# Reordering of the prologue on ScalarE, TensorE and VectorE: second chunk's normalise and transpose moved earlier, remaining layer-norm statistics and scales regrouped over steps 0 and 1

A Trainium2 kernel in raw Bass, reviewed for correctness before it was run.

## The reference

~~~python
import numpy as np
import jax
import jax.numpy as jnp
def _softmax(x, axis=-1):
    return jax.nn.softmax(x, axis=axis)
def _gelu(x):
    return jax.nn.gelu(x, approximate=True)
def _silu(x):
    return jax.nn.silu(x)
def _sigmoid(x):
    return jax.nn.sigmoid(x)
def _layernorm(x, axis=-1, eps=1e-05):
    m = jnp.mean(x, axis=axis, keepdims=True)
    v = jnp.var(x, axis=axis, keepdims=True)
    return (x - m) / jnp.sqrt(v + eps)
def _scatter_add(tgt, idx, src, axis=0):
    return tgt.at[idx].add(src)
def _segment_sum(src, seg, n):
    return jax.ops.segment_sum(src, seg, n)
kernel_name = 'mk_seq_preln_d1_jaxref_r8_267e6a'
def setup_inputs(seed: int=0):
    np.random.seed(seed)
    _w = jnp.asarray
    def _L0_attn_setup():
        import jax, jax.numpy as jnp
        import numpy as np
        def _parallel_scan_affine(log_a, b):
            T = log_a.shape[1]
            la, bv = (log_a, b)
            stride = 1
            while stride < T:
                la_prev = jnp.roll(la, stride, axis=1).at[:, :stride, :].set(0.0)
                bv_prev = jnp.roll(bv, stride, axis=1).at[:, :stride, :].set(0.0)
                bv = jnp.exp(la) * bv_prev + bv
                la = la + la_prev
                stride *= 2
            return bv
        key = jax.random.key(seed)
        kx, kwz, kwh = jax.random.split(key, 3)
        B, T, D = (4, 512, 128)
        x = jax.random.normal(kx, (B, T, D), dtype=jnp.float32)
        Wz = jax.random.normal(kwz, (D, D), dtype=jnp.float32) * 0.02
        bz = jnp.zeros((D,), dtype=jnp.float32)
        Wh = jax.random.normal(kwh, (D, D), dtype=jnp.float32) * 0.02
        bh = jnp.zeros((D,), dtype=jnp.float32)
        return {'x': x, 'Wz': Wz, 'bz': bz, 'Wh': Wh, 'bh': bh}
    _L0_attn_in = _L0_attn_setup()
    def _L0_ffn_setup():
        import jax, jax.numpy as jnp
        import numpy as np
        from jax.scipy.linalg import expm
        B, S, D, E, K, NROT = (2, 256, 128, 8, 2, 3)
        DF = 4 * D
        EPS = 1e-05
        key = jax.random.key(seed)
        ks = jax.random.split(key, 8)
        s = lambda d: 1.0 / np.sqrt(d)
        return {'x': jax.random.normal(ks[0], (B, S, D), jnp.float32), 'ln_g': jnp.ones((D,), jnp.float32), 'ln_b': jnp.zeros((D,), jnp.float32), 'abel_w': jax.random.normal(ks[1], (D, D), jnp.float32) * s(D), 'abel_b': jnp.zeros((D,), jnp.float32), 'gate_w_moe': jax.random.normal(ks[2], (D, E), jnp.float32) * s(D), 'gate_b_moe': jnp.zeros((E,), jnp.float32), 'w1': jax.random.normal(ks[3], (E, D, DF), jnp.float32) * s(D), 'b1': jnp.zeros((E, DF), jnp.float32), 'w2': jax.random.normal(ks[4], (E, DF, D), jnp.float32) * s(DF), 'b2': jnp.zeros((E, D), jnp.float32), 'gens': jax.random.normal(ks[5], (NROT, D, D), jnp.float32) * 0.02, 'mix_w': jax.random.normal(ks[6], (2 * D, 1), jnp.float32) * s(2 * D), 'mix_b': jnp.zeros((1,), jnp.float32)}
    _L0_ffn_in = _L0_ffn_setup()
    _d = {'L0_attn_x': _L0_attn_in['x'], 'L0_attn_Wz': _L0_attn_in['Wz'], 'L0_attn_bz': _L0_attn_in['bz'], 'L0_attn_Wh': _L0_attn_in['Wh'], 'L0_attn_bh': _L0_attn_in['bh'], 'L0_ffn_ln_g': _L0_ffn_in['ln_g'], 'L0_ffn_ln_b': _L0_ffn_in['ln_b'], 'L0_ffn_abel_w': _L0_ffn_in['abel_w'], 'L0_ffn_abel_b': _L0_ffn_in['abel_b'], 'L0_ffn_gate_w_moe': _L0_ffn_in['gate_w_moe'], 'L0_ffn_gate_b_moe': _L0_ffn_in['gate_b_moe'], 'L0_ffn_w1': _L0_ffn_in['w1'], 'L0_ffn_b1': _L0_ffn_in['b1'], 'L0_ffn_w2': _L0_ffn_in['w2'], 'L0_ffn_b2': _L0_ffn_in['b2'], 'L0_ffn_gens': _L0_ffn_in['gens'], 'L0_ffn_mix_w': _L0_ffn_in['mix_w'], 'L0_ffn_mix_b': _L0_ffn_in['mix_b']}
    _x0 = _d['L0_attn_x']
    _d['L0_attn_x'] = jax.random.normal(jax.random.fold_in(jax.random.key(seed), 1), (32, 256, 128), dtype=_x0.dtype)
    del _x0
    return _d
def reference(L0_attn_x, L0_attn_Wz, L0_attn_bz, L0_attn_Wh, L0_attn_bh, L0_ffn_ln_g, L0_ffn_ln_b, L0_ffn_abel_w, L0_ffn_abel_b, L0_ffn_gate_w_moe, L0_ffn_gate_b_moe, L0_ffn_w1, L0_ffn_b1, L0_ffn_w2, L0_ffn_b2, L0_ffn_gens, L0_ffn_mix_w, L0_ffn_mix_b):
    def _L0_attn_ref(x, Wz, bz, Wh, bh):
        import jax, jax.numpy as jnp
        import numpy as np
        def _parallel_scan_affine(log_a, b):
            T = log_a.shape[1]
            la, bv = (log_a, b)
            stride = 1
            while stride < T:
                la_prev = jnp.roll(la, stride, axis=1).at[:, :stride, :].set(0.0)
                bv_prev = jnp.roll(bv, stride, axis=1).at[:, :stride, :].set(0.0)
                bv = jnp.exp(la) * bv_prev + bv
                la = la + la_prev
                stride *= 2
            return bv
        z = jax.nn.sigmoid(jnp.einsum('btd,ed->bte', x, Wz) + bz)
        h_tilde = jnp.einsum('btd,ed->bte', x, Wh) + bh
        log_a = jnp.log(1.0 - z + 1e-08)
        b = z * h_tilde
        h_out = _parallel_scan_affine(log_a, b)
        return h_out
    def _L0_ffn_ref(x, ln_g, ln_b, abel_w, abel_b, gate_w_moe, gate_b_moe, w1, b1, w2, b2, gens, mix_w, mix_b):
        import jax, jax.numpy as jnp
        import numpy as np
        from jax.scipy.linalg import expm
        B, S, D, E, K, NROT = (2, 256, 128, 8, 2, 3)
        DF = 4 * D
        EPS = 1e-05
        residual = x
        mu = jnp.mean(x, axis=-1, keepdims=True)
        var = jnp.mean((x - mu) ** 2, axis=-1, keepdims=True)
        xn = (x - mu) * jax.lax.rsqrt(var + EPS) * ln_g + ln_b
        abel = jax.nn.gelu(xn @ abel_w + abel_b, approximate=False)
        logits = xn @ gate_w_moe + gate_b_moe
        tw, ti = jax.lax.top_k(logits, K)
        tw = jax.nn.softmax(tw, axis=-1)
        onehot = (ti[..., None] == jnp.arange(E)).astype(tw.dtype)
        wdense = jnp.sum(tw[..., None] * onehot, axis=2)
        h = jax.nn.gelu(jnp.einsum('bsd,edf->besf', xn, w1) + b1[None, :, None, :], approximate=False)
        eo = jnp.einsum('besf,efd->besd', h, w2) + b2[None, :, None, :]
        moe = jnp.einsum('besd,bse->bsd', eo, wdense)
        rot = expm(gens[0])
        for i in range(1, NROT):
            rot = rot @ expm(gens[i])
        nonabel = moe @ rot
        combined = jnp.concatenate([abel, nonabel], axis=-1)
        g = jax.nn.sigmoid(combined @ mix_w + mix_b)
        return residual + abel * (1.0 - g) + nonabel * g
    x = L0_attn_x
    x = x + _L0_attn_ref(_layernorm(x, axis=-1), L0_attn_Wz, L0_attn_bz, L0_attn_Wh, L0_attn_bh)
    x = x + _L0_ffn_ref(_layernorm(x, axis=-1), L0_ffn_ln_g, L0_ffn_ln_b, L0_ffn_abel_w, L0_ffn_abel_b, L0_ffn_gate_w_moe, L0_ffn_gate_b_moe, L0_ffn_w1, L0_ffn_b1, L0_ffn_w2, L0_ffn_b2, L0_ffn_gens, L0_ffn_mix_w, L0_ffn_mix_b)
    return x
_drawn_inputs = setup_inputs
def setup_inputs(seed=0):
    import zlib
    import numpy as np
    out = dict(_drawn_inputs(seed))
    spreads = {'L0_attn_bz': (0.0, 0.656),
     'L0_attn_bh': (0.0, 0.1),
     'L0_ffn_ln_g': (1.0, 0.2),
     'L0_ffn_ln_b': (0.0, 0.1),
     'L0_ffn_abel_b': (0.0, 0.532),
     'L0_ffn_gate_b_moe': (0.0, 0.1),
     'L0_ffn_b1': (0.0, 0.499),
     'L0_ffn_b2': (0.0, 0.368)}
    factors = {'L0_attn_Wz': 2.692}
    for name, (base, spread) in spreads.items():
        noise = np.random.default_rng([zlib.crc32(name.encode()), seed]).standard_normal(out[name].shape)
        drawn = base * np.exp(spread * noise) if base else spread * noise
        out[name] = jnp.asarray(drawn.astype(out[name].dtype))
    for name, factor in factors.items():
        out[name] = (out[name] * factor).astype(out[name].dtype)
    return out
~~~

## The kernel before

This version passed the check below.

Parts that the change does not touch are left out, as marked.

~~~python
from contextlib import ExitStack
import concourse.bass as bass
from concourse import mybir
F32 = mybir.dt.float32
F16 = mybir.dt.float16
BF16 = mybir.dt.bfloat16
I32 = mybir.dt.int32
U32 = mybir.dt.uint32
ALU = mybir.AluOpType
ACT = mybir.ActivationFunctionType
AX = mybir.AxisListType
P = 128
EPS = 1e-5
A_GUARD = 1e-8
WSCALE = 256.0
MAGIC = float(0x5F3759DF)
def gru_moe_block(nc, x, wz, bz, wh, bh, ln_g, ln_b, abel_w, abel_b, gate_w, gate_b,
                  w1, b1, w2, b2, gens, mix_w, mix_b, out):
    B, T, D = x.shape
    E, _, DF = w1.shape
    NROT = gens.shape[0]
    assert D == P and T % P == 0 and DF % P == 0
    TOK = B * T
    NT = TOK // P
    CT = 4
    NCH = NT // CT
    CW = CT * P
    BPC = CW // T
    FB = DF // P
    NP = E * (E - 1) // 2
    HT = 2
    TS = HT * P
    REGION = TOK + TS
    SPARE = NP * REGION
    NS = TOK // TS + NP - 1
    ROW = P + 5
    W_LO, W_HI, SCALE_R, MEAN_R, TOKEN = P, P + 1, P + 2, P + 3, P + 4
    NX = 4
    RB = 4
    NG = -(-NS // RB)
    XT = NT // NX
    SQUARINGS = NCH - 2 * RB
    assert NS + RB <= P and TOK % TS == 0 and NCH % RB == 0
    assert SQUARINGS == E and SQUARINGS % 2 == 0 and E % RB == 0
    PAIRS = [(a, b) for a in range(E) for b in range(a + 1, E)]
    x_tiles = x.rearrange("b t d -> (b t) d").rearrange("(n p) d -> p n d", p=P)
    out_rows = out.rearrange("b t d -> (b t) d")
    slots = nc.dram_tensor("slots", [SPARE + TS, ROW], F32).ap()
    ctx = ExitStack()
    with ctx:
        def sb(name, shape, dt=F32):
            return ctx.enter_context(nc.sbuf_tensor(name, shape, dt))
        def sem(name):
            return ctx.enter_context(nc.semaphore(name))
        bank = [ctx.enter_context(nc.psum_tensor(f"bank{i}", [P, 512], F32)) for i in range(8)]
# ... lines 56 to 67 left out
        guard_c = sb("guard_c", [P, 1])
        tok_no = sb("tok_no", [P, NT])
        row_sel = sb("row_sel", [2, 2])
        zero_row = sb("zero_row", [P, HT, ROW])
        x_all = sb("x_all", [P, NT, P])
        wz_n = sb("wz_n", [P, P])
        wh_n = sb("wh_n", [P, P])
# ... lines 75 to 112 left out
        RG = NROT * P
# ... lines 114 to 119 left out
        rot = sb("rot", [P, P])
        st0 = sb("st0", [P, NT, 6])
        mv0 = sb("mv0", [P, NT, 2])
        nw0 = sb("nw0", [P, 4, NT])
        shift0 = sb("shift0", [P, NT])
        xn = [sb(f"xn{i}", [P, CT, P]) for i in range(2)]
        x_t = sb("x_t", [P, CW])
# ... lines 127 to 175 left out
        def in_x(blocks):
            k = placed[0]
            placed[0] += blocks
            assert placed[0] <= NT
            return x_all[:, k:k + blocks, :]
        h_f = [in_x(FB * HT).rearrange("p (f s) d -> p f (s d)", f=FB) for k in range(2)]
# ... lines 182 to 192 left out
        w2_in = sem("w2_in")
        x_in = [sem(f"x_in{i}") for i in range(NX)]
        spare_in = sem("spare_in")
        consts = sem("consts")
# ... lines 197 to 281 left out
        def after(eng, s, n):
            if not isinstance(n, int) or n > 0:
                eng.wait_ge(s, n)
        def wait_apart(eng, *waits):
# ... lines 286 to 298 left out
        def load_experts(eng, table, group):
            table.clear()
            _, v = nc.values_load_multi_w_load_instructions(
                plan_e[:, bass.ds(group, 1), :].rearrange("p a n -> p (a n)"), engines=[eng], min_val=0, max_val=E - 1,
                skip_runtime_bounds_check_because="the plan's experts come from lo_tab and hi_tab")
            for k in range(-1, RB):
                table[k] = (v[k + 1], v[k + 2 + RB])
        def known(j, n):
            return j if isinstance(j, int) else None
        NEWTON = 11
        def rsqrt(dve, tab, s, base_count, first_src_done):
# ... lines 310 to 321 left out
            for _ in range(3):
# ... lines 323 to 327 left out
                link(nc.vector.scalar_tensor_tensor(y, u, 1.5, y, ALU.add, ALU.mult))
            assert n[0] == NEWTON
        STAT_FIRST = 2 + 1 + NEWTON + 1
        STAT_ALL = STAT_FIRST + 2 * (NX - 1) + 1 + NEWTON + 1
        BIAS = 9
        NEWTON1 = NEWTON + 2
        ROUTE = 11
        CONSTS = 21 + 2 * NP
        ACT_PREP = 9
        PE_PREP = 7
        DVE_PREP = 11
        PLAN = 15
        @block.sync
        def _(sp):
# ... lines 342 to 345 left out
            def load_x(c):
                sp.dma_start(x_all[:, c * XT:(c + 1) * XT, :], x_tiles[:, c * XT:(c + 1) * XT, :]).then_inc(x_in[c], 16)
            load_x(0)
            for dst, src in (
# ... lines 350 to 357 left out
            ):
                sp.dma_start(dst, src).then_inc(small_in, 16)
            for c in range(1, NX):
                load_x(c)
            sp.dma_start(w1_n[:], w1.rearrange("e d f -> d e f")).then_inc(w1_in, 16)
# ... lines 363 to 379 left out
            def step(j, half, par, quarter, slot):
                jj = known(j, 0)
                if jj is not None and jj >= NS:
                    return
                at = sp.value_load(plan_row[:, bass.ds(j, 1)], min_val=0, max_val=SPARE)
# ... lines 385 to 390 left out
        def _(pool):
# ... lines 392 to 420 left out
            done(pool.iota(part_no[:], pattern=[[0, 1]], base=0, channel_multiplier=1, **exact))
            done(pool.iota(tok_no[:], pattern=[[P, NT]], base=0, channel_multiplier=1, **exact))
            for k, (a, b) in enumerate(PAIRS):
                done(pool.memset(lo_tab[:, k:k + 1], float(a)))
                done(pool.memset(hi_tab[:, k:k + 1], float(b)))
            assert n[0] == CONSTS
            def step(i, half, par, quarter, slot):
                ii = known(i, 0)
# ... lines 429 to 471 left out
        def _(act):
            n = [0]
            def done(ins):
                n[0] += 1
                ins.then_inc(prep_act, 1)
            act.wait_ge(attn_in, 64)
            done(act.activation(nbz[:], bz_c[:], ACT.Gelu))
            act.wait_ge(prep_act, 1)
            done(act.mul(nbz[:], bz_c[:], -0.5))
            act.wait_ge(prep_pe, 1)
            done(act.copy(wzh_t[:].rearrange("p a b -> p (a b)"), bank[0][:, 0:2 * P]))
            act.wait_ge(prep_pe, 2)
            done(act.copy(a_1t, bank[1][:, 0:RG]))
            act.wait_ge(prep_pe, 3)
            done(act.copy(a_2, bank[1][:, 0:RG]))
            done(act.copy(a_2t, bank[2][:, 0:RG]))
            act.wait_ge(prep_pe, 4)
            done(act.copy(a_3, bank[3][:, 0:RG]))
            done(act.mul(a_4t, bank[4][:, 0:RG], 1.0 / 24.0))
            def normalize(i, par):
                after(act, xt_psum, i - 1)
                for t in range(CT):
                    c = i * CT + t
                    ins = act.activation(xn[par][:, t, :], x_all[:, bass.ds(c, 1), :].rearrange("p a d -> p (a d)"),
                                         ACT.Identity, bias=shift0[:, bass.ds(c, 1)], scale=nw0[:, 1, bass.ds(c, 1)])
                ins.then_inc(xn_ready, 1)
            def turned(i):
                act.wait_ge(xt_psum, i + 1)
                after(act, v_psum, i)
                act.copy(x_t[:], bank[0][:]).then_inc(xt_ready, 1)
            def projected(i):
                act.wait_ge(u_psum, i + 1)
                act.activation(tneg[:], bank[1][:], ACT.Tanh, bias=nbz[:], scale=-0.5).then_inc(tneg_ready, 1)
                act.wait_ge(v_psum, i + 1)
                after(act, bneg_done, i)
                act.activation(hcand[:], bank[2][:], ACT.Identity, bias=bh_c[:]).then_inc(hcand_ready, 1)
                act.wait_ge(tneg_ready, i + 1)
                act.activation(omz[:], tneg[:], ACT.Identity, bias=half_c[:], scale=0.5).then_inc(omz_done, 1)
            def decay(i, par):
                act.wait_ge(omz_done, i + 1)
                after(act, scan_done, i - 1)
                act.activation(acoef[par][:], omz[:], ACT.Identity, bias=guard_c[:]).then_inc(acoef_ready, 1)
            act.wait_ge(stat0, STAT_FIRST)
            act.wait_ge(consts, CONSTS)
            normalize(0, 0)
            turned(0)
            projected(0)
            decay(0, 0)
            normalize(1, 1)
            act.wait_ge(prep_pe, 5)
            act.copy(em[0][:], bank[5][:, 0:RG]).then_inc(sq_copied, 1)
            act.wait_ge(prep_pe, 6)
            done(act.copy(gb_all[:], bank[7][:, 0:E]))
            assert n[0] == ACT_PREP
            act.wait_ge(prep_pe, PE_PREP)
            act.copy(emt[0][:], bank[7][:, 0:RG]).then_inc(sq_copied, 1)
            turned(1)
            def step(i, half, par, quarter, slot):
                ii = known(i, 0)
                if ii is None or ii < NCH - 1:
                    projected(i + 1)
                if ii == XT // CT - 2:
                    act.wait_ge(stat0, STAT_ALL)
                if ii is None or ii < NCH - 2:
                    normalize(i + 2, par)
                if ii is None or ii < NCH - 1:
                    decay(i + 1, 1 - par)
                if ii == RB - 1:
                    act.wait_ge(w1_in, 16)
                    act.wait_ge(prep_dve, 9)
                if ii is None or ii >= 2:
                    act.wait_ge(gap_ready, i - 1)
                    after(act, pos_ready, i - 2)
                    act.activation(th[:], gaps[:], ACT.Tanh).then_inc(th_ready, 1)
                if ii is None or 1 <= ii <= NCH:
                    act.wait_ge(y2t_psum, i)
                    after(act, lg_psum, i - 1)
                    act.copy(y2_t[:], bank[4][:]).then_inc(y2t_ready, 1)
                if ii is None or ii < NCH:
                    act.wait_ge(h_psum, i + 1)
                    after(act, x1_ready, i)
                    act.copy(h_row[:], bank[3][:]).then_inc(h_copied, 1)
                if ii is None or ii < NCH - 2:
                    turned(i + 2)
                if ii is None:
                    act.wait_ge(sq_psum, i - RB + 1)
                    act.copy(em[1 - par][:], bank[5][:, 0:RG]).then_inc(sq_copied, 1)
                    act.copy(emt[1 - par][:], bank[7][:, 0:RG]).then_inc(sq_copied, 1)
                    ex = bass.ds(i - RB, 1)
                    act.wait_ge(x1_ready, i)
                    act.activation(w1_s[par], w1_n[:, ex, :].rearrange("p a n -> p (a n)"), ACT.Identity,
                                   scale=g256[:, 0:1]).then_inc(w1_s_done, 1)
                    act.wait_ge(w1_s_done, i - RB + 1)
                    act.copy(w1_hi[:, ex, :].rearrange("p a n -> p (a n)"), w1_s[par]).then_inc(w1_hi_done, 1)
                if ii == NCH - RB:
                    act.wait_ge(f_psum, 1)
                    act.copy(b1_t[:], bank[5][:, 384:384 + E * FB])
                    for k in range(2):
                        act.copy(b2_t[:, :, k], bank[5][:, 448:448 + E])
                    act.copy(f_s[:].rearrange("p a b -> p (a b)"), bank[5][:, 0:2 * P]).then_inc(f_copied, 1)
                if ii == NCH - RB + 1:
                    act.wait_ge(rot_psum, 1)
# ... lines 574 to 599 left out
            def tile(j, half, par, quarter, slot):
                jj = known(j, 0)
                if slot == 0 and (jj is None or jj < NS):
                    load_experts(mybir.EngineType.Activation, experts, quarter)
                def up(k):
# ... lines 605 to 642 left out
        def _(pe):
            n = [0]
            def done(ins):
                n[0] += 1
                ins.then_inc(prep_pe, 1)
            def mm(o, lhs, rhs, start=True, stop=True):
                return pe.matmul(o, lhs, rhs, start=start, stop=stop)
            def g(t, k):
                return t[:, k * P:(k + 1) * P]
            pe.wait_ge(consts, CONSTS)
            pe.wait_ge(attn_in, 64)
            pe.transpose(bank[0][:, 0:P], wz_n[:], ident[:])
            done(pe.transpose(bank[0][:, P:2 * P], wh_n[:], ident[:]))
            pe.wait_ge(prep_dve, 1)
            for k in range(NROT):
                ins = pe.transpose(g(bank[1], k), g(a_1, k), ident[:])
            done(ins)
            pe.wait_ge(prep_act, 4)
            for k in range(NROT):
                mm(g(bank[1], k), g(a_1t, k), g(a_1, k))
                ins = mm(g(bank[2], k), g(a_1, k), g(a_1t, k))
            done(ins)
            pe.wait_ge(prep_act, 6)
            for k in range(NROT):
                mm(g(bank[3], k), g(a_1t, k), g(a_2, k))
                ins = mm(g(bank[4], k), g(a_2, k), g(a_2t, k))
            done(ins)
            def turn(i, par):
                pe.wait_ge(xn_ready, i + 1)
                after(pe, xt_ready, i)
                for t in range(CT):
                    ins = pe.transpose(g(bank[0], t), xn[par][:, t, :], ident[:])
                ins.then_inc(xt_psum, 1)
            def project(i):
                pe.wait_ge(xt_ready, i + 1)
                after(pe, tneg_ready, i)
                mm(bank[1][:], wzh_t[:, 0, :], x_t[:]).then_inc(u_psum, 1)
                after(pe, hcand_ready, i)
                mm(bank[2][:], wzh_t[:, 1, :], x_t[:]).then_inc(v_psum, 1)
            turn(0, 0)
            project(0)
            pe.wait_ge(prep_act, 8)
            pe.wait_ge(prep_dve, 6)
            for k in range(NROT):
                mm(g(bank[5], k), g(a_4t, k), g(q_s, k), stop=False)
                ins = mm(g(bank[5], k), ident[:], g(p_s, k), start=False)
            done(ins)
            pe.wait_ge(small_in, 16 * 11)
            pe.wait_ge(prep_dve, 8)
            mm(bank[7][:, 0:E], beta_all[:], gw_n[:], stop=False)
            done(mm(bank[7][:, 0:E], ones_f[:], gb_r[:], start=False))
            pe.wait_ge(sq_copied, 1)
            pe.wait_ge(prep_act, ACT_PREP)
            for k in range(NROT):
                ins = pe.transpose(g(bank[7], k), g(em[0], k), ident[:])
            done(ins)
            assert n[0] == PE_PREP
            turn(1, 1)
            def w2_turn(ex):
                for f in range(FB):
                    ins = pe.transpose(g(bank[(3, 0)[ex % 2]], f), w2_n[:, ex * FB + f, :], ident[:])
                ins.then_inc(w2t_psum, 1)
            def squaring(par):
                e, et = em[par], emt[par]
                for k in range(NROT):
                    mm(g(bank[5], k), g(et, k), g(e, k), stop=False)
                    mm(g(bank[5], k), ident2[:], g(e, k), start=False)
                    mm(g(bank[7], k), g(e, k), g(et, k), stop=False)
                    ins = mm(g(bank[7], k), ident2[:], g(et, k), start=False)
                ins.then_inc(sq_psum, 1)
            def first_two():
                e, et = em[SQUARINGS % 2], emt[SQUARINGS % 2]
                mm(g(bank[5], 0), g(et, 0), g(e, 1), stop=False)
                mm(g(bank[5], 0), ident[:], g(e, 0), start=False, stop=False)
                mm(g(bank[5], 0), ident[:], g(e, 1), start=False)
                mm(g(bank[5], 1), g(e, 1), g(et, 0), stop=False)
                mm(g(bank[5], 1), ident[:], g(et, 0), start=False, stop=False)
                mm(g(bank[5], 1), ident[:], g(et, 1), start=False).then_inc(f_psum, 1)
            def rotation():
                e = em[SQUARINGS % 2]
                mm(g(bank[5], 2), f_s[:, 1, :], g(e, 2), stop=False)
                mm(g(bank[5], 2), ident[:], f_s[:, 0, :], start=False, stop=False)
                mm(g(bank[5], 2), ident[:], g(e, 2), start=False, stop=False)
                mm(g(bank[5], 2), ident[:], ident[:], start=False).then_inc(rot_psum, 1)
            def step(i, half, par, quarter, slot):
                ii = known(i, 0)
                a = ii is None or ii < NCH
                b = ii is None or 1 <= ii <= NCH
                c = ii is None or ii >= 2
                if ii is None or ii < NCH - 1:
                    project(i + 1)
                if ii is None:
                    pe.wait_ge(sq_copied, 2 * (i - RB + 1))
                    squaring(par)
                if ii == NCH - RB:
                    pe.wait_ge(sq_copied, 2 * (SQUARINGS + 1))
                    pe.transpose(bank[5][:, 384:384 + E * FB], b1_n[:], ident[0:E * FB, 0:E * FB])
                    pe.transpose(bank[5][:, 448:448 + E], b2_n[:], ident[0:E, 0:E])
                    first_two()
                if ii == NCH - RB + 1:
                    pe.wait_ge(f_copied, 1)
                    rotation()
                if ii is not None and NCH - RB <= ii < NCH:
                    pe.wait_ge(w1_in, 16)
                    k = ii - (NCH - RB)
# ... lines 748 to 788 left out
                if ii is None or ii < NCH - 2:
                    turn(i + 2, par)
                if b:
                    pe.wait_ge(y2t_ready, i)
# ... lines 793 to 823 left out
            def tile(j, half, par, quarter, slot):
                jj = known(j, 0)
                if slot == 0:
                    load_experts(mybir.EngineType.PE, experts, quarter)
                def turn(j, slot, n):
                    pe.wait_ge(row_in[slot], 16 * n)
                    after(pe, xlo_ready, j)
# ... lines 831 to 847 left out
                def down(k):
# ... lines 849 to 851 left out
                    for f in range(FB):
                        at = bass.ds(e * FB + f, 1)
                        hi, lo = (w[:, at, :].rearrange("p a n -> p (a n)") for w in (w2_hi, w2_lo))
                        for h in range(HT):
                            o, part_h = g(bank[5 + k], h), slice(h * P, (h + 1) * P)
                            mm(o, h_hi[k][1 - par][:, f, part_h], hi, start=(f == 0 and h == 0), stop=False)
                            mm(o, h_hi[k][1 - par][:, f, part_h], lo, start=False, stop=False)
                            mm(o, h_lo[k][1 - par][:, f, part_h], hi, start=False, stop=False)
# ... lines 860 to 864 left out
                if jj == 0:
                    turn(0, 0, 1)
                if here:
                    up(0)
# ... lines 869 to 881 left out
                if jj is None or jj < NS - 1:
                    turn(j + 1, (slot + 1) % RB, quarter + (slot + 1) // RB + 1)
                if here:
                    up(1)
# ... lines 886 to 889 left out
        def _(dve):
# ... lines 891 to 905 left out
            def stat(ins):
                m[0] += 1
                ins.then_inc(stat0, 1)
            def stats(c):
                dve.wait_ge(x_in[c], 16)
                for t in range(c * XT, (c + 1) * XT):
                    ins = nc.vector.bn_stats(st0[:, t, :], x_all[:, t, :])
                stat(ins)
                dve.wait_ge(stat0, m[0])
                for t in range(c * XT, (c + 1) * XT):
                    ins = nc.vector.bn_aggr(mv0[:, t, :], st0[:, t, :])
                stat(ins)
            def scales(first, last):
                at = slice(first, last)
                dve.wait_ge(stat0, m[0])
                stat(nc.vector.tensor_scalar(nw0[:, 0, at], mv0[:, at, 1], EPS, None, ALU.add))
                base_count = m[0]
                rsqrt(dve, nw0[:, :, at], stat0, base_count, lambda: dve.wait_ge(stat0, base_count))
                m[0] += NEWTON
                dve.wait_ge(stat0, m[0])
                stat(nc.vector.scalar_tensor_tensor(shift0[:, at], mv0[:, at, 0], -1.0, nw0[:, 1, at], ALU.mult, ALU.mult))
            stats(0)
            scales(0, XT)
            assert m[0] == STAT_FIRST
            dve.wait_ge(prep_act, 8)
            dve.wait_ge(consts, CONSTS)
            def g3(t):
                return t.rearrange("p (g d) -> p g d", g=NROT)
            id3 = ident[:].rearrange("p (a d) -> p a d", a=1).broadcast_to([P, NROT, P])
            done(nc.vector.scalar_tensor_tensor(p_s, a_2, 0.5, a_1, ALU.mult, ALU.add))
            done(nc.vector.scalar_tensor_tensor(g3(q_s), g3(a_1), 1.0 / 5, id3, ALU.mult, ALU.add))
            dve.wait_ge(prep_dve, 3)
            done(nc.vector.scalar_tensor_tensor(p_s, a_3, 1.0 / 6, p_s, ALU.mult, ALU.add))
            done(nc.vector.scalar_tensor_tensor(q_s, a_2, 1.0 / 30, q_s, ALU.mult, ALU.add))
            dve.wait_ge(prep_dve, 5)
            done(nc.vector.scalar_tensor_tensor(q_s, a_3, 1.0 / 210, q_s, ALU.mult, ALU.add))
            dve.wait_ge(small_in, 16 * 11)
            done(nc.vector.tensor_scalar(gw[:], gw_n[:], g_c[:, 0:1], None, ALU.mult))
            done(nc.vector.tensor_copy(beta_all[:], beta_c[:, 0:1].broadcast_to([P, P])))
            done(nc.vector.tensor_scalar(g256[:], g_c[:], WSCALE, None, ALU.mult))
            dve.wait_ge(prep_dve, 9)
            done(nc.vector.tensor_scalar(aw_hi[:], aw_n[:], g256[:, 0:1], None, ALU.mult))
            stats(1)
            dve.wait_ge(prep_dve, 10)
            done(nc.vector.scalar_tensor_tensor(aw_lo[:], aw_n[:], g256[:, 0:1], aw_hi[:], ALU.mult, ALU.subtract))
            assert n[0] == DVE_PREP
            def scan_input(i):
                dve.wait_ge(omz_done, i + 1)
                dve.wait_ge(hcand_ready, i + 1)
                nc.vector.scalar_tensor_tensor(bneg[:], omz[:], 1.0, hcand[:], ALU.subtract, ALU.mult).then_inc(bneg_done, 1)
            scan_input(0)
            def step(i, half, par, quarter, slot):
                ii = known(i, 0)
                a = ii is None or ii < NCH
                b = ii is None or 1 <= ii <= NCH
                c = ii is None or ii >= 2
                rb, rc = rows[(slot - 1) % RB], rows[(slot - 2) % RB]
                n1, r1 = (i - 1) * NEWTON1, (i - 2) * ROUTE
                v, y, t, u = (nw1[:, k, :] for k in range(4))
                if c:
                    if ii == 2:
                        dve.wait_ge(prep_act, ACT_PREP)
                    dve.wait_ge(lg_psum, i - 1)
                    nc.vector.tensor_tensor(lg[:], bank[6][:, 0:CT * E].rearrange("p (t e) -> p t e", t=CT),
                                            gb_all[:].rearrange("p (a e) -> p a e", a=1).broadcast_to([P, CT, E]),
                                            ALU.add).then_inc(lg_copied, 1)
                    wait_apart(dve, (lg_copied, i - 1))
                    for k in range(CT):
                        ins = nc.vector.max(mx[:, k, :], lg[:, k, :])
                    ins.then_inc(route, 1)
                    wait_apart(dve, (route, r1 + 1))
                    for k in range(CT):
                        ins = nc.vector.max_index(mi[:, k, :], mx[:, k, :], lg[:, k, :])
                    ins.then_inc(route, 1)
                    nc.vector.tensor_tensor(gap[:], mx[:, :, 0], mx[:, :, 1], ALU.subtract).then_inc(route, 1)
                if b:
                    dve.wait_ge(x1_ready, i)
                    for k in range(CT):
                        ins = nc.vector.bn_stats(st1[:, k, :], x1[:, k, :])
                    ins.then_inc(st1_done, 1)
                if c:
                    dve.wait_ge(route, r1 + 3)
                    nc.vector.tensor_copy(idx[:], mi[:, :, 0:2]).then_inc(route, 1)
                if b:
                    wait_apart(dve, (st1_done, i))
                    for k in range(CT):
                        ins = nc.vector.bn_aggr(mv1[:, k, :], st1[:, k, :])
                    ins.then_inc(mv1_done, 1)
                if c:
                    dve.wait_ge(route, r1 + 4)
                    nc.vector.tensor_tensor(elo[:], idx[:, :, 0], idx[:, :, 1], ALU.min).then_inc(route, 1)
                    nc.vector.tensor_tensor(sgn[:], idx[:, :, 0], idx[:, :, 1], ALU.is_lt).then_inc(route, 1)
                    nc.vector.tensor_tensor(ehi[:], idx[:, :, 0], idx[:, :, 1], ALU.max).then_inc(route, 1)
                if b:
                    dve.wait_ge(mv1_done, i)
                    nc.vector.tensor_scalar(nw1[:, 0, 0:CT], mv1[:, :, 1], EPS, None, ALU.add).then_inc(newton, 1)
                    nc.vector.tensor_scalar(nw1[:, 0, CT:2 * CT], mv1[:, :, 1], 1.0 + EPS, EPS * EPS,
                                            ALU.mult, ALU.add).then_inc(newton, 1)
                if c:
                    dve.wait_ge(route, r1 + 7)
                    nc.vector.scalar_tensor_tensor(gaps[:], sgn[:], -0.5, gap[:], ALU.add, ALU.mult).then_inc(gap_ready, 1)
                    nc.vector.tensor_scalar(pr1[:], elo[:], -0.5, (2 * E - 3) / 2, ALU.mult, ALU.add).then_inc(route, 1)
                if b:
                    dve.wait_ge(newton, n1 + 2)
                    nc.vector.tensor_scalar(t.bitcast(I32), v.bitcast(I32), 1, None, ALU.logical_shift_right)\
# ... lines 1011 to 1027 left out
                    nc.vector.scalar_tensor_tensor(u, t, -0.5, v, ALU.mult, ALU.mult).then_inc(newton, 1)
                def newton_end(k):
                    dve.wait_ge(newton, n1 + 6 + 3 * k)
                    nc.vector.scalar_tensor_tensor(y, u, 1.5, y, ALU.add, ALU.mult).then_inc(newton, 1)
                def one_hot():
                    dve.wait_ge(route, r1 + 10)
                    nc.vector.tensor_tensor(
                        hot[:], pair_no[:].rearrange("p (a n) -> p a n", a=1).broadcast_to([P, CT, NP]),
                        pair[:].rearrange("p (t a) -> p t a", a=1).broadcast_to([P, CT, NP]), ALU.is_equal).then_inc(hot_ready, 1)
                def hot_sum():
                    dve.wait_ge(hot_ready, i - 1)
                    nc.vector.tensor_reduce(hsum[:], hot[:].rearrange("p t n -> p n t"), AX.X, ALU.add).then_inc(route, 1)
                if b:
                    newton_step(0, one_hot if c else None)
                elif c:
                    one_hot()
                if c:
                    hot_sum()
                if b:
                    newton_end(0)
                    newton_step(1)
                if b:
                    newton_end(1)
                if b:
                    newton_step(2)
                    after(dve, scattered[(slot - 1) % RB], 16 * CT * (quarter if slot else quarter - 1))
                    nc.vector.tensor_copy(rb[:, :, MEAN_R], mv1[:, :, 0])
                    nc.vector.tensor_copy(rb[:, :, TOKEN], tok_no[:, bass.ds((i - 1) * CT, CT)])
                    newton_end(2)
                if b:
                    dve.wait_ge(newton, n1 + NEWTON1)
                    for k in range(CT):
                        ins = nc.vector.tensor_scalar(rb[:, k, 0:P], x1[:, k, :], mv1[:, k, 0:1],
                                                      nw1[:, 1, CT + k:CT + k + 1], ALU.subtract, ALU.mult)
                    ins.then_inc(y2_ready, 1)
                    nc.vector.tensor_tensor(sy[:], nw1[:, 0, CT:2 * CT], nw1[:, 1, CT:2 * CT], ALU.mult).then_inc(sy_done, 1)
                if a:
                    dve.wait_ge(bneg_done, i + 1)
                    dve.wait_ge(acoef_ready, i + 1)
                    after(dve, h_psum, i - 1)
                    for k in range(BPC):
                        at = slice(k * T, (k + 1) * T)
                        ins = nc.vector.tensor_tensor_scan(hseq[par][:, at], acoef[par][:, at], bneg[:, at], 0.0,
                                                           ALU.mult, ALU.subtract)
                    ins.then_inc(scan_done, 1)
                if ii is not None and ii < NX - 2:
                    stats(ii + 2)
                    if ii == NX - 3:
                        scales(XT, NT)
                        assert m[0] == STAT_ALL
                if b:
                    dve.wait_ge(sy_done, i)
                    nc.vector.scalar_tensor_tensor(rb[:, :, SCALE_R], nw1[:, 1, 0:CT], 1.0, sy[:], ALU.add, ALU.mult)
                if c:
                    dve.wait_ge(rank_psum, i - 1)
                    nc.vector.tensor_tensor(rsel[:].rearrange("p t n -> p (t n)"), hot[:].rearrange("p t n -> p (t n)"),
                                            bank[6][:, P:P + CT * NP], ALU.mult).then_inc(rank_done, 1)
                    dve.wait_ge(route, r1 + 11)
                    nc.vector.tensor_tensor(carry[:], carry[:], hsum[:], ALU.add).then_inc(carry_ready, 1)
                    dve.wait_ge(th_ready, i - 1)
                    nc.vector.tensor_scalar(rc[:, :, W_LO], th[:], 0.5 / WSCALE, 0.5 / WSCALE, ALU.mult, ALU.add)
                    nc.vector.tensor_scalar(rc[:, :, W_HI], th[:], -0.5 / WSCALE, 0.5 / WSCALE, ALU.mult, ALU.add)
                    dve.wait_ge(rank_done, i - 1)
                    nc.vector.tensor_reduce(rank[:], rsel[:], AX.X, ALU.add).then_inc(rank_sum, 1)
                    dve.wait_ge(rank_sum, i - 1)
                    nc.vector.scalar_tensor_tensor(pos[(slot - 2) % RB][:], pair[:], float(REGION), rank[:],
                                                   ALU.mult, ALU.add).then_inc(pos_ready, 1)
                if ii is None or ii < NCH - 1:
                    scan_input(i + 1)
                if ii == NCH:
                    dve.wait_ge(bt_psum, 1)
                    dve.wait_ge(f_copied, 1)
                    nc.vector.tensor_tensor(b1_s[:], bank[7][:, 128:128 + E * FB], b1_t[:], ALU.add).then_inc(bias_step, 1)
                    dve.wait_ge(bias_copied, 1)
                    rows_split(ab_hl[:], ab_h[:], ab_l[:], ab_s[:], 1)
            walk(dve, step, NCH, RB)
            k = [0]
            def link(ins):
                k[0] += 1
                ins.then_inc(plan_step, 1)
                dve.wait_ge(plan_step, k[0])
            counts = bank[7][:, 0:NP]
            dve.wait_ge(counts_psum, 1)
            nc.vector.tensor_tensor(pad_at[:], pad_base[0:1, :], bank[7][0:1, 0:NP], ALU.add).then_inc(pads_ready, 1)
            tiles, upto, first, at_or_after, tmp, ones_np = (pl[:, q, :] for q in range(6))
            p_no, p_first, used, within = pc[:, 0:1], pc[:, 1:2], pc[:, 2:3], pc[:, 3:4]
            link(nc.vector.tensor_scalar(cnt_i[:, 0, :], counts, float(TS - 1), None, ALU.add))
            link(nc.vector.tensor_scalar(cnt_i[:, 1, :], cnt_i[:, 0, :], TS.bit_length() - 1, None, ALU.logical_shift_right))
            link(nc.vector.tensor_scalar(tiles, cnt_i[:, 1, :], 1.0, None, ALU.max))
            link(nc.vector.tensor_tensor_scan(upto, ones_np, tiles, 0.0, ALU.mult, ALU.add))
            link(nc.vector.tensor_tensor(first, upto, tiles, ALU.subtract))
            link(nc.vector.tensor_scalar(at_or_after, first, part_no[:, 0:1], None, ALU.is_le))
            nc.vector.tensor_reduce(p_no, at_or_after, AX.X, ALU.add)
            link(nc.vector.tensor_tensor(tmp, at_or_after, first, ALU.mult))
            link(nc.vector.tensor_reduce(p_first, tmp, AX.X, ALU.max))
# ... lines 1123 to 1133 left out
            link(nc.vector.tensor_scalar(plan_f[:, 2:3], within, float(SPARE), None, ALU.add))
            assert k[0] == PLAN
            dve.wait_ge(plan_psum, 1)
            W = RB + 1
# ... lines 1138 to 1209 left out
NAMES = ["L0_attn_x", "L0_attn_Wz", "L0_attn_bz", "L0_attn_Wh", "L0_attn_bh", "L0_ffn_ln_g", "L0_ffn_ln_b",
         "L0_ffn_abel_w", "L0_ffn_abel_b", "L0_ffn_gate_w_moe", "L0_ffn_gate_b_moe", "L0_ffn_w1", "L0_ffn_b1",
         "L0_ffn_w2", "L0_ffn_b2", "L0_ffn_gens", "L0_ffn_mix_w", "L0_ffn_mix_b"]
def kernel(**inputs):
# ... lines 1214 to 1218 left out
    for name in NAMES:
        a = np.ascontiguousarray(inputs[name])
        arrays[f"in_{name}"] = a
        args.append(nc.dram_tensor(f"in_{name}", a.shape, mybir.dt.from_np(a.dtype), kind="ExternalInput").ap())
    shape = inputs["L0_attn_x"].shape
    args.append(nc.dram_tensor("result", shape, F32, kind="ExternalOutput").ap())
# ... lines 1225 to 1228 left out
~~~

## The change

The change shortens the start of the pipelined attention phase. ScalarE normalises chunk 1 before the decay of chunk 0, and chunk 1 is transposed and copied into `x_t` before the rest of the matrix-exponential preparation, so that step 0 finds its projection input ready. VectorE takes the statistics of the last two input loads together at the end of step 0. It computes their scales at the start of step 1, well before ScalarE needs them in step 2.

~~~diff
--- before.py
+++ after.py
@@ -515,18 +515,18 @@
             act.wait_ge(consts, CONSTS)
             normalize(0, 0)
             turned(0)
             projected(0)
+            normalize(1, 1)
             decay(0, 0)
-            normalize(1, 1)
+            turned(1)
             act.wait_ge(prep_pe, 5)
             act.copy(em[0][:], bank[5][:, 0:RG]).then_inc(sq_copied, 1)
             act.wait_ge(prep_pe, 6)
             done(act.copy(gb_all[:], bank[7][:, 0:E]))
             assert n[0] == ACT_PREP
             act.wait_ge(prep_pe, PE_PREP)
             act.copy(emt[0][:], bank[7][:, 0:RG]).then_inc(sq_copied, 1)
-            turned(1)
             def step(i, half, par, quarter, slot):
                 ii = known(i, 0)
                 if ii is None or ii < NCH - 1:
                     projected(i + 1)
@@ -686,8 +686,9 @@
             for k in range(NROT):
                 mm(g(bank[5], k), g(a_4t, k), g(q_s, k), stop=False)
                 ins = mm(g(bank[5], k), ident[:], g(p_s, k), start=False)
             done(ins)
+            turn(1, 1)
             pe.wait_ge(small_in, 16 * 11)
             pe.wait_ge(prep_dve, 8)
             mm(bank[7][:, 0:E], beta_all[:], gw_n[:], stop=False)
             done(mm(bank[7][:, 0:E], ones_f[:], gb_r[:], start=False))
@@ -696,9 +697,8 @@
             for k in range(NROT):
                 ins = pe.transpose(g(bank[7], k), g(em[0], k), ident[:])
             done(ins)
             assert n[0] == PE_PREP
-            turn(1, 1)
             def w2_turn(ex):
                 for f in range(FB):
                     ins = pe.transpose(g(bank[(3, 0)[ex % 2]], f), w2_n[:, ex * FB + f, :], ident[:])
                 ins.then_inc(w2t_psum, 1)
@@ -961,8 +961,11 @@
                 c = ii is None or ii >= 2
                 rb, rc = rows[(slot - 1) % RB], rows[(slot - 2) % RB]
                 n1, r1 = (i - 1) * NEWTON1, (i - 2) * ROUTE
                 v, y, t, u = (nw1[:, k, :] for k in range(4))
+                if ii == 1:
+                    scales(XT, NT)
+                    assert m[0] == STAT_ALL
                 if c:
                     if ii == 2:
                         dve.wait_ge(prep_act, ACT_PREP)
                     dve.wait_ge(lg_psum, i - 1)
@@ -1069,13 +1072,11 @@
                         at = slice(k * T, (k + 1) * T)
                         ins = nc.vector.tensor_tensor_scan(hseq[par][:, at], acoef[par][:, at], bneg[:, at], 0.0,
                                                            ALU.mult, ALU.subtract)
                     ins.then_inc(scan_done, 1)
-                if ii is not None and ii < NX - 2:
-                    stats(ii + 2)
-                    if ii == NX - 3:
-                        scales(XT, NT)
-                        assert m[0] == STAT_ALL
+                if ii == 0:
+                    for load in range(2, NX):
+                        stats(load)
                 if b:
                     dve.wait_ge(sy_done, i)
                     nc.vector.scalar_tensor_tensor(rb[:, :, SCALE_R], nw1[:, 1, 0:CT], 1.0, sy[:], ALU.add, ALU.mult)
                 if c:
~~~

## The check

The check is the build for the chip, then a run in the instruction-level simulator with its race detector on. The run must end, and the outputs must be finite and agree with the reference within bounds. The ways it can end:

A. it passes
B. a data race: two accesses to the same memory (SBUF, PSUM or DRAM) that nothing orders, a PSUM bank conflict among them
C. a semaphore race: a wait that different increments can meet, or an increment or clear that is not ordered with a wait and can change what the wait sees
D. deadlock or hang: instructions wait on each other for ever, whether the build finds the cycle, the simulator stops, or the run times out
E. NaN or inf turns up in an output or on the way
F. wrong values: finite, but they differ from the reference by more than the check allows
G. a read of memory that was never written or still holds another tile's data, or an access out of bounds
H. the build refuses the kernel: no space, an operand or instruction that the hardware rules do not allow, or a check of the builder such as low-precision accumulation
I. the chip stops the program with an error

## The review, before the run

Sizes: TOK = 8192, NT = 64, CT = 4, NCH = 16, NX = 4, XT = 16. Chunks 0 to 3 use the first load's scales. Chunk 4 is the first to need the others.

**Deadlock in the prologue (highest risk).**
- ScalarE now runs normalize(0), turned(0), projected(0), normalize(1), decay(0), turned(1), then the waits on `prep_pe` 5, 6 and 7.
- TensorE runs turn(0), project(0), the fifth `done`, turn(1), the sixth, then the seventh.
- TensorE's fifth stage needs `prep_act` 8, which ScalarE reaches before normalize(0). It also needs `prep_dve` 6, and VectorE reaches that with no ScalarE wait beyond `prep_act` 8.
- turn(1) needs `xn_ready` 2 and `xt_ready` 1. Both come before ScalarE's turned(1) in its stream.
- turned(1) needs `xt_psum` 2 and `v_psum` 1. TensorE issues both before it waits for `sq_copied` 1 or `ACT_PREP`.
- The two moves match. Had only ScalarE moved, turned(1) would wait on a turn(1) queued behind `pe.wait_ge(sq_copied, 1)`, a cycle. The diff moves both, so no cycle remains.

**Bank 0 and `x_t`.**
- turn(1) overwrites bank 0 after `after(pe, xt_ready, i)` with i = 1, so turned(0) has finished reading.
- turned(1) overwrites `x_t` after `v_psum` 1, so both matmuls of project(0) have read it.
- project(1) waits for `xt_ready` 2.
- turn(2) waits for `xt_ready` 2 and `xn_ready` 3. normalize(2) waits for `xt_psum` 1 before it reuses `xn[0]`.

**Banks 5 and 7.** Moving turned(1) removes the ordering "emt copied before `xt_ready` 2". The visible later users do not rely on it: squaring waits for `2 * (i - RB + 1)` on `sq_copied`, which is 2 at i = 4. The seventh stage still waits for `ACT_PREP` before it overwrites the `gb_all` source in bank 7. Some TensorE step lines are not shown, but a hidden write to bank 7 in the first steps would have to skip that semaphore.

**ScalarE scratch.** decay(0) still waits for `omz_done` 1 and precedes projected(1), the next writer of `omz`. normalize(1) touches only `xn[1]`. The views `a_4t`, `p_s` and `q_s` may alias other buffers. However, xn[1], acoef[0] and x_t could all be written before TensorE's fifth stage in the old order too, so no new alias hazard is visible.

**`stat0` counts.**
- stats(0) gives 2 and scales gives 13, so `STAT_FIRST` is 15.
- stats(1), stats(2) and stats(3) add 6, giving 21.
- The second scales adds 13, giving 34. `STAT_ALL` is 15 + 6 + 1 + 11 + 1 = 34, so the assertion holds.
- All increments come from VectorE in order, and the waits use the running `m[0]`.
- ScalarE waits for `STAT_ALL` at ii = 2, before normalize(4). VectorE issues scales at the top of step 1, before it waits for `x1_ready` 1, so that wait cannot be circular.

**Statistics data.** stats(2) and stats(3) each wait for their own `x_in[c]`. The SP queue issues those loads in a plain loop with no compute wait in the visible lines. The new blocking of step 0 on load 3 costs time only. scales(16, 64) starts with `dve.wait_ge(stat0, m[0])`, which covers the last `bn_aggr`.

**`nw0` and `shift0`.** VectorE writes columns 16 to 63 while ScalarE may be in normalize(2) or normalize(3), which read columns 8 to 15. These are disjoint. normalize(3) was already unordered against scales in the passing version.

**Loop copies.** `ii == 0` and `ii == 1` are static steps, because `known` gives None for runtime trips, so nothing repeats in the loop.

**Numerics, shapes and dtypes.** Every instruction is unchanged and only positions differ. No operand becomes illegal, and no read precedes its write.

The place that deserves the least trust is the removed ordering between the `emt[0]` copy and `xt_ready` 2, because part of the TensorE step is hidden.

A 93%, B 3%, C 1%, D 1%, E 0.3%, F 0.7%, G 0.5%, H 0.3%, I 0.2%.

Forecast: A.

## The result

The version failed with a data race.

~~~text
RaceCondition: Single-core race (core 0)
WRITE(bneg) without proper synchronization with prior op READ(bneg) which is DVE instruction #198, but this WRITE is only synchronized with DVE instructions through #197.
Prior Instruction I-6772 : DVE TensorScalarPtr wait:S[acoef_ready]>=2 out=[dt.float32@hseq1_set:[[512, 128], [1, 256]]] in=[dt.float32@acoef1_set:[[512, 128], [1, 256]], 0, dt.float32@bneg_set:[[512, 128], [1, 256]]] op0=AluOpType.mult reverse0=False op1=AluOpType.subtract reverse1=False apply_transpose=False is_tensor_scalar_addr=False is_scalar_tensor_tensor=True is_tensor_tensor_scan=True negate_second_output=False 
Current Instruction I-6778 : DVE TensorScalarPtr wait:S[hcand_ready]>=3 out=[dt.float32@bneg_set:[[512, 128], [1, 512]]] in=[dt.float32@omz_set:[[512, 128], [1, 512]], 1, dt.float32@hcand_set:[[512, 128], [1, 512]]] op0=AluOpType.subtract reverse0=False op1=AluOpType.mult reverse1=False apply_transpose=False is_tensor_scalar_addr=False is_scalar_tensor_tensor=True is_tensor_tensor_scan=False negate_second_output=False  update:S[bneg_done]++1
~~~

## The repair

A later version passed the same check. Against the failing version:

~~~diff
--- before.py
+++ after.py
@@ -944,18 +944,19 @@
             done(nc.vector.tensor_copy(beta_all[:], beta_c[:, 0:1].broadcast_to([P, P])))
             done(nc.vector.tensor_scalar(g256[:], g_c[:], WSCALE, None, ALU.mult))
             dve.wait_ge(prep_dve, 9)
             done(nc.vector.tensor_scalar(aw_hi[:], aw_n[:], g256[:, 0:1], None, ALU.mult))
             stats(1)
             dve.wait_ge(prep_dve, 10)
             done(nc.vector.scalar_tensor_tensor(aw_lo[:], aw_n[:], g256[:, 0:1], aw_hi[:], ALU.mult, ALU.subtract))
             assert n[0] == DVE_PREP
             def scan_input(i):
+                after(dve, scan_done, i)
                 dve.wait_ge(omz_done, i + 1)
                 dve.wait_ge(hcand_ready, i + 1)
                 nc.vector.scalar_tensor_tensor(bneg[:], omz[:], 1.0, hcand[:], ALU.subtract, ALU.mult).then_inc(bneg_done, 1)
             scan_input(0)
             def step(i, half, par, quarter, slot):
                 ii = known(i, 0)
                 a = ii is None or ii < NCH
                 b = ii is None or 1 <= ii <= NCH
                 c = ii is None or ii >= 2
~~~

## Why

**The fault.** `bneg` is one buffer with two users on VectorE. `scan_input` writes all 512 columns. The scan in `step` reads them in two halves, since `BPC = CW // T` is 512 / 256 = 2. Before the repair `scan_input` waited only for `omz_done` and `hcand_ready`. It had no wait on `scan_done`, so the overwrite of `bneg` relied on whatever other wait happened to lie between the scan and the next `scan_input`.

**The trip.** The reported write waits for `hcand_ready` 3, so it is `scan_input(2)`, issued at the end of step 1. The prior read waits for `acoef_ready` 2 and shows no update, so it is the first of step 1's two scans. Only the second carries `scan_done`.

**What ordered the pair before.** The old code ran `stats(ii + 2)` after the scan in steps 0 and 1, and in step 1 `scales(XT, NT)` as well. Both contain `dve.wait_ge(stat0, m[0])` on VectorE instructions issued after the scan. The checker counts a wait on a later VectorE instruction as covering the earlier ones, so the scan was covered. These waits were written for the statistics, but they also guarded `bneg`.

**What the change did, step by step.**
- Step 0: `stats(2)` and `stats(3)` follow the scan, and their `stat0` waits still cover it before `scan_input(1)`.
- Step 1: `scales(XT, NT)` now runs at the top of the step, ahead of the scan. After the scan the only wait left before those of `scan_input(2)` is `dve.wait_ge(sy_done, i)`. The `sy` instruction is the last one issued before the scan.
- Step 2 and later: `c` is true, so the waits on `rank_done` and `rank_sum`, for instructions issued after the scan, cover it.

Step 1 is the only step left bare. This fits the message: synchronised "through #197", with the scan at #198. That #197 is `sy` is read from the code order, since the message does not name it.

**No other engine closes the gap.**
- `hcand_ready` 3 implies `bneg_done` 2, which is `scan_input(1)` and precedes the scan of step 1.
- In the lines shown, `projected(2)` opens ScalarE's step 1. Through `h_psum` 1 in its step 0 it can follow the scan of step 0, but not that of step 1.

**The repair.** `after(dve, scan_done, i)` makes `scan_input(2)` wait for `scan_done` 2, the second scan of step 1. As the queue is in order, this covers the first scan too. It is a cure: it states the write-after-read dependency where the write is, for every trip. For i = 0 `after` issues nothing. In the other steps it repeats an ordering that already existed.

The repair is that one line, and the later version passed with everything else in the change kept. The ScalarE and TensorE moves, the `stat0` counts and the bank 0, 5 and 7 traffic therefore caused no failure of their own under this check. Moving a statistics instruction and the `stat0` wait for it back behind step 1's scan should also satisfy the checker (not run), but it would bring back the accidental guard.

**Not settled.** The message names only the first scan. The second reads the other half of `bneg`, was equally uncovered, and would presumably have been reported too (not run).

## On a chip

Nothing shown settles whether silicon would go wrong. The Trainium skill's page "VectorE: DVE Perf Modes" measures stale data for a same-engine read after a write with no semaphore, not for a write after a read. By the code the second scan and the `SCALE_R` instruction lie between the reported read and the write, and the skill calls VectorE's queue strict FIFO, so harm looks unlikely but is not excluded.

## The review in hindsight

The forecast was A, with 3% on B, and the review never mentions `bneg`. What went wrong is an omission. "All increments come from VectorE in order, and the waits use the running `m[0]`" is true, but the review looked at the moved `stat0` waits only for their count and for the data of the statistics. It did not ask what else they guarded. "Every instruction is unchanged and only positions differ" is also true, but a wait in a new position covers different instructions.

The review did ask the right question on the other side, when it looked at the removed ordering between the `emt[0]` copy and `xt_ready` 2. It did not ask it for VectorE.

The printed code was enough. `scan_input` has no wait on `scan_done`, and `scan_input(i + 1)` closes each step before step `NCH - 1`. Listing the waits between the scan and that call for ii = 0, 1 and 2 gives `stat0` among others, then only `sy_done`, then `rank_done` and `rank_sum` among others. Since `sy` is issued before the scan, step 1 stands open.

Its clearance of the prologue reordering, the `stat0` arithmetic and bank 0 held up, as the repaired version kept all of that and passed.

## What to carry to other kernels

When a change moves a wait, list every earlier instruction on that engine which the wait happened to cover, not only the data it was written for. For each buffer overwritten on the same engine that reads it, look for a wait on the reader's own completion. If there is none, find the wait that stands in for it on every trip, above all on the first trips, where conditional parts of the step are absent. Program order on VectorE alone did not satisfy the race detector here.
